# Attention, normalisation and a routed top-2 expert feed-forward layer

A Trainium2 kernel in raw Bass, and a series of changes to it. Each change is traced through the code, then its result is given.

The kernel runs attention over 32 batches in a software pipeline in which every engine walks the same `periods`, and GpSimd scatters normalised token rows, with gate and row index, into per-expert regions of the DRAM tensor `slots`. VectorE then builds `table`, which gives each of 39 tiles of 512 slots its start row and its expert. A second pipeline, `steps`, handles the tiles: the sync queue loads rows and weights, TensorE transposes and multiplies, ScalarE applies Gelu, and VectorE makes most of the high and low parts and the gated result. GpSimd adds that result to `out` by accumulating indirect DMAs. Many buffers are rings of two or four, and explicit counting semaphores order their use.

## The inputs

The reference program's inputs, by name, type and shape:

~~~text
L0_attn_x: float32 [32, 256, 128]
L0_attn_Wq: float32 [128, 128]
L0_attn_bq: float32 [128]
L0_attn_Wk: float32 [128, 128]
L0_attn_bk: float32 [128]
L0_attn_Wv: float32 [128, 1024]
L0_attn_bv: float32 [1024]
L0_attn_gamma: float32 [128]
L0_attn_beta: float32 [128]
L0_ffn_centroids: float32 [8, 128]
L0_ffn_W1: float32 [8, 128, 512]
L0_ffn_b1: float32 [8, 512]
L0_ffn_W2: float32 [8, 512, 128]
L0_ffn_b2: float32 [8, 128]
~~~

## The kernel

This version passes the check below. Parts that the changes do not touch are left out, as marked.

~~~python
from contextlib import ExitStack
import concourse.bass as bass
from concourse import mybir
ALU = mybir.AluOpType
ACT = mybir.ActivationFunctionType
AX = mybir.AxisListType
F32 = mybir.dt.float32
F32R = mybir.dt.float32r
BF16 = mybir.dt.bfloat16
I32 = mybir.dt.int32
P = 128
B, S, D = 32, 256, 128
H = 8
DK = D // H
EPS = 1e-5
TILES = B * S // P
PAIR = 2
RING = 4
M_ROW = 96
E = 8
DFF = 4 * D
FC = DFF // P
TOP_K = 2
SLOTS = 512
ROWS = B * S
REGION = ROWS + SLOTS
FFN_TILES = (ROWS * TOP_K + E * (SLOTS - 1)) // SLOTS
WIDTH = D + 2
def build(nc, x_in, Wq, bq, Wk, bk, Wv, bv, gamma, beta, cent, W1, b1, W2, b2, out):
    with ExitStack() as ctx:
        def sb(name, shape, dt=F32):
            return ctx.enter_context(nc.sbuf_tensor(name, shape, dt))
        def sem(name):
            return ctx.enter_context(nc.semaphore(name))
# ... lines 35 to 93 left out
        slot_f = sb("slot_f", [P, TOP_K, 4])
        slot_idx = [sb(f"slot_idx{n}", [P, TOP_K, 4], I32) for n in range(2)]
        e_desc_i = sb("e_desc_i", [P, E], I32)
        e_desc = sb("e_desc", [P, E])
        region_i = sb("region_i", [P, E], I32)
        region = sb("region", [P, E])
        token_i = sb("token_i", [P, 4], I32)
        token = sb("token", [P, 4])
        total = sb("total", [P, E])
        tiles_i = sb("tiles_i", [P, 2, E], I32)
        tiles_f = sb("tiles_f", [P, E])
        tiles_end = sb("tiles_end", [P, E])
        ones_e = sb("ones_e", [P, E])
        tile_i = sb("tile_i", [P, FFN_TILES], I32)
        tile_n = sb("tile_n", [P, FFN_TILES])
        passed = sb("passed", [P, FFN_TILES, E])
        passed_end = sb("passed_end", [P, FFN_TILES, E])
        tile_e = sb("tile_e", [P, FFN_TILES])
        tile_start = sb("tile_start", [P, FFN_TILES])
        tile_k = sb("tile_k", [P, FFN_TILES])
        tile_row = sb("tile_row", [P, FFN_TILES])
        table = sb("table", [P, FFN_TILES, 2], I32)
        pad_start = sb("pad_start", [P, E], I32)
        pad_rows = sb("pad_rows", [P, SLOTS // P, WIDTH])
        slots = nc.dram_tensor("slots", (E * REGION + SLOTS, WIDTH), F32).ap()
        b_all = sb("b_all", [P, E, FC + 1])
        b_cur = [sb(f"b_cur{n}", [P, FC + 1]) for n in range(4)]
        tick = [sb(f"tick{n}", [P, 1]) for n in range(2)]
        gate_row = [sb(f"gate_row{n}", [P, SLOTS // P, 2]) for n in range(4)]
        y_tile = [sb(f"y_tile{n}", [P, SLOTS // P, WIDTH]) for n in range(4)]
        ps_max = [ctx.enter_context(nc.psum_tensor(f"ps_max{n}", [P, 2, S], F32)) for n in range(2)]
        ps_st = [ctx.enter_context(nc.psum_tensor(f"ps_st{n}", [P, 2, 2, S], F32)) for n in range(2)]
        ps_av = ctx.enter_context(nc.psum_tensor("ps_av", [P, 2, S], F32))
        ps_misc = ctx.enter_context(nc.psum_tensor("ps_misc", [P, 512], F32))
        w_loaded = sem("w_loaded")
        w_ready = sem("w_ready")
        const_ready = sem("const_ready")
        zeros_ready = sem("zeros_ready")
        kzeros_ready = sem("kzeros_ready")
        ones_ready = sem("ones_ready")
        x_loaded = [sem(f"x_loaded{n}") for n in range(2)]
# ... lines 135 to 158 left out
        stored = sem("stored")
        x1_stored = sem("x1_stored")
        b_loaded = sem("b_loaded")
        tabling, table_ready = sem("tabling"), sem("table_ready")
        padded = sem("padded")
        y_loaded = [sem(f"y_loaded{n}") for n in range(4)]
        w1_loaded = [sem(f"w1_loaded{n}") for n in range(2)]
        w2_loaded = [sem(f"w2_loaded{n}") for n in range(2)]
        w1_hi_ready, w1_lo_ready = sem("w1_hi_ready"), sem("w1_lo_ready")
        w2_hi_ready, w2_lo_ready = sem("w2_hi_ready"), sem("w2_lo_ready")
        b_ready = sem("b_ready")
        yT2_psum, y_hi_ready, y_lo_ready = sem("yT2_psum"), sem("y_hi_ready"), sem("y_lo_ready")
        h_psum, h_f32_ready, h_hi_ready, h_lo_ready = sem("h_psum"), sem("h_f32_ready"), sem("h_hi_ready"), sem("h_lo_ready")
        o_psum, oT_ready, o_tok_psum, res_ready = sem("o_psum"), sem("oT_ready"), sem("o_tok_psum"), sem("res_ready")
        added = [sem(f"added{n}") for n in range(2)]
        ticked = sem("ticked")
        gate_row_ready = sem("gate_row_ready")
        cent_loaded = sem("cent_loaded")
        centT_psum, centT_ready = sem("centT_psum"), sem("centT_ready")
        iota_ready = sem("iota_ready")
        floats_ready = sem("floats_ready")
        route_const = sem("route_const")
        bn2_ready, mv2_ready = sem("bn2_ready"), sem("mv2_ready")
        var2_ready, rstd2_ready = sem("var2_ready"), sem("rstd2_ready")
        y_ready, y_copied = sem("y_ready"), sem("y_copied")
        yT_psum, yT_ready = sem("yT_psum"), sem("yT_ready")
        logits_ready, expn_ready = sem("logits_ready"), sem("expn_ready")
        gating = sem("gating")
        picked_ready = sem("picked_ready")
# ... lines 188 to 190 left out
        N_W = 8 * 16
        GATING = 26
        def wait(eng, s, value):
            if not isinstance(value, int) or value > 0:
                eng.wait_ge(s, value)
        class Period:
            def __init__(self, i, r):
                self.i, self.r, self.fixed = i, r, isinstance(i, int)
                self.odd = r % 2 == 1
            def batch(self, lag):
                o = self.r - lag
                b = self.i * 4 + o
                if self.fixed and not 0 <= b < B:
                    return None
                return b, self.i + o // 4, o % 4
            def pair(self, lead):
                o = self.r + lead
                assert o % 2 == 0
                n = self.i * 2 + o // 2
                if self.fixed and not 0 <= n < B // 2:
                    return None
                return n, (o // 2) % 2
        def same_parity(t, lead):
            return t.i + (t.r + lead) // 4
        def periods(eng, body):
            for j in range(-3, 12):
                body(Period(j // 4, j % 4))
            with eng.Fori(3, 7) as i:
                for r in range(4):
                    body(Period(i, r))
            for j in range(28, 42):
                body(Period(j // 4, j % 4))
        def cols(t, first, count):
            pattern = "p h t s -> p (h t s)" if len(t.shape) == 4 else "p h s -> p (h s)"
            return t[:].rearrange(pattern)[:, first * 512:(first + count) * 512]
        w1_raw = [cols(probs[0], n, 1) for n in range(2)]
        w2_raw = [cols(probs[0], 2 + n, 1) for n in range(2)]
        h_f32 = [cols(probs[1], n, 1) for n in range(2)]
        oT = [cols(probs[1], 2 + n, 1) for n in range(2)]
        res = [cols(probs[1], 4 + n, 1) for n in range(2)]
        w1_hi = [cols(q_stack[0], n, 1) for n in range(2)]
        w2_hi = [cols(q_stack[0], 2 + n, 1) for n in range(2)]
        w1_lo = [cols(q_stack[1], n, 1) for n in range(2)]
        w2_lo = [cols(q_stack[1], 2 + n, 1) for n in range(2)]
# ... lines 235 to 243 left out
            def __init__(self, i, r):
                self.i, self.r, self.fixed = i, r, isinstance(i, int)
            def tile(self, lead):
                o = self.r + lead
                n = self.i * 4 + o
                if self.fixed and not 0 <= n < FFN_TILES:
                    return None
                return n, self.i + o // 4, o % 4
        def steps(eng, body):
            last = (FFN_TILES - 3) // 4
            for t in range(-2, 4):
                body(Step(t // 4, t % 4))
            with eng.Fori(1, last) as i:
                for r in range(4):
                    body(Step(i, r))
            for t in range(4 * last, FFN_TILES + 2):
                body(Step(t // 4, t % 4))
        def since(n, back):
            return not isinstance(n, int) or n >= back
        def loads(i, r, ring):
            return 16 * (i + 1) if ring == 4 else 16 * (i * 2 + r // 2 + 1)
        block = ctx.enter_context(nc.Block())
        @block.sync
        def _(sp):
            xt = x_in.rearrange("b (c p) d -> p (b c) d", p=P)
            out_t = out.rearrange("b (c p) d -> p (b c) d", p=P)
            def load_x(n, par):
                sp.dma_start(X1[:, bass.ds(n * 4, 4), :], xt[:, bass.ds(n * 4, 4), :]).then_inc(x_loaded[par], 16)
            load_x(0, 0)
            sp.dma_start(gamma_c[:], gamma.rearrange("(p o) -> p o", o=1)).then_inc(w_loaded, 16)
# ... lines 274 to 281 left out
            def body(t):
                if not t.odd:
                    p = t.pair(4)
                    if p and not (t.fixed and p[0] < 2):
                        wait(sp, bn_ready, 4 * (p[0] - 1))
                        load_x(*p)
# ... lines 288 to 302 left out
                if nb:
                    b = nb[0]
                    wait(sp, x1_ready, b + 1)
                    sp.dma_start(out_t[:, bass.ds(b * 2, 2), :], X1[:, bass.ds(b * 2, 2), :]).then_inc(x1_stored, 16)
            sp.dma_start(cent_raw[:], cent).then_inc(cent_loaded, 16)
            for f in range(FC):
# ... lines 309 to 317 left out
                    sp.wait_ge(scattered[n][k], 64 * B // 4)
            sp.wait_ge(table_ready, 1)
            tiled = slots.rearrange("(c p) w -> p c w", p=P)
            sp.dma_start(tiled[:, E * REGION // P:, :], pad_rows[:]).then_inc(padded, 16)
            for e in range(E):
                start = sp.value_load(pad_start[0:1, e:e + 1], min_val=e * REGION, max_val=e * REGION + ROWS)
                sp.dma_start(slots[bass.ds(start, SLOTS), :].rearrange("(c p) w -> p c w", p=P),
                             pad_rows[:]).then_inc(padded, 16)
            def load(t):
                if t.tile(2):
                    n, i, r = t.tile(2)
                    e = sp.value_load(table[0:1, bass.ds(n, 1), 1:2].rearrange("p a b -> p (a b)"), min_val=0, max_val=E - 1)
                    row = sp.value_load(table[0:1, bass.ds(n, 1), 0:1].rearrange("p a b -> p (a b)"), min_val=0, max_val=E * REGION)
                    if not since(n, 1):
                        sp.wait_ge(padded, 16 * (E + 1))
                    if since(n, 4):
                        sp.wait_ge(yT2_psum, n - 3)
                        sp.wait_ge(gate_row_ready, n - 3)
                    sp.dma_start(y_tile[r][:], slots[bass.ds(row, SLOTS), :].rearrange("(c p) w -> p c w", p=P)).then_inc(y_loaded[r], 16)
                    if since(n, 2):
                        sp.wait_ge(w1_lo_ready, n - 1)
                    sp.dma_start(w1_raw[r % 2], W1[bass.ds(e, 1), :, :].rearrange("e d f -> d (e f)")).then_inc(w1_loaded[r % 2], 16)
                if t.tile(1):
                    n, i, r = t.tile(1)
                    e = sp.value_load(table[0:1, bass.ds(n, 1), 1:2].rearrange("p a b -> p (a b)"), min_val=0, max_val=E - 1)
                    if since(n, 2):
                        sp.wait_ge(w2_lo_ready, n - 1)
                    sp.dma_start(w2_raw[r % 2].rearrange("p (f d) -> p f d", f=FC),
                                 W2[bass.ds(e, 1), :, :].rearrange("e (f p) d -> p (e f) d", p=P)).then_inc(w2_loaded[r % 2], 16)
            steps(sp, load)
        @block.gpsimd
        def _(pool):
            pool.memset(minus_half[:], -0.5).then_inc(const_ready, 1)
            pool.memset(ident[:], 0.0).then_inc(const_ready, 1)
            for n in range(RING):
                pool.memset(k_stack[n][:].bitcast(F32), 0.0)
            for n in range(2):
                last = pool.memset(v_aug[n][:], 0.0)
            last.then_inc(kzeros_ready, 1)
            pool.wait_ge(kzeros_ready, 1)
            for n in range(RING):
                last = pool.memset(k_stack[n][M_ROW:M_ROW + 1, :, :].bitcast(F32), 1.0)
            last.then_inc(kzeros_ready, 1)
            pool.wait_ge(kzeros_ready, 2)
            for n in range(2):
                last = pool.memset(v_aug[n][:, :, :, DK:DK + 1], 1.0)
            last.then_inc(ones_ready, 1)
            pool.iota(e_desc_i[:], pattern=[[-1, E]], base=E, channel_multiplier=0).then_inc(iota_ready, 1)
            pool.iota(region_i[:], pattern=[[REGION, E]], base=0, channel_multiplier=0).then_inc(iota_ready, 1)
            pool.iota(token_i[:], pattern=[[P, 4]], base=0, channel_multiplier=1).then_inc(iota_ready, 1)
            pool.iota(tile_i[:], pattern=[[1, FFN_TILES]], base=0, channel_multiplier=0).then_inc(iota_ready, 1)
            pool.memset(ones_bf[:], 1.0).then_inc(route_const, 1)
            pool.memset(ones_e[:], 1.0).then_inc(route_const, 1)
            pool.memset(picked[:], 0.0).then_inc(route_const, 1)
            pool.memset(pad_rows[:], 0.0).then_inc(route_const, 1)
            pool.memset(tick[0][:], 0.0).then_inc(route_const, 1)
            pool.wait_ge(route_const, 5)
            pool.affine_select(out=before[:], in_=ones_bf[:], compare_op=ALU.is_gt, fill=0.0, base=0,
                               pattern=[[1, P]], channel_multiplier=-1).then_inc(route_const, 1)
            pool.memset(pad_rows[:, :, D + 1].bitcast(I32), 2 * ROWS).then_inc(route_const, 1)
            pool.wait_ge(const_ready, 2)
            pool.affine_select(out=ident[:], in_=ident[:], compare_op=ALU.not_equal, fill=1.0, base=0,
                               pattern=[[-1, P]], channel_multiplier=1).then_inc(const_ready, 1)
            def body(t):
                if t.odd:
                    p = t.pair(3)
                    if p:
                        n = p[0]
                        wait(pool, var_ready, n + 1)
# ... lines 387 to 392 left out
                if nb:
# ... lines 394 to 396 left out
                    pool.tensor_tensor(att_n[par][:], att[par][:, :, :, 0:DK],
                                       rden[par][:].unsqueeze(3).to_broadcast([P, 2, 8, DK]),
                                       ALU.mult).then_inc(att_n_ready, 1)
                    wait(pool, att_n_ready, b + 1)
                    xs = X1[:, bass.ds(b * 2, 2), :]
                    pool.tensor_tensor(xs, xs, att_n[par][:].rearrange("p g m d -> p g (m d)"),
                                       ALU.add).then_inc(x1_ready, 1)
                if pr:
                    n, par_s = pr
                    for c in range(4):
                        pool.indirect_dma_start(slots, bass.IndirectOffsetOnAxis(slot_idx[par_s][:, k, c:c + 1], 0),
                                                y_row[par_s][k][:, c, :], None).then_inc(scattered[par_s][k], 16)
                p = t.pair(-5) if t.odd else None
                if p:
                    n = p[0]
                    wait(pool, var2_ready, n + 1)
                    wait(pool, y_ready, n)
                    pool.tensor_tensor(rstd2[:], var2[:], minus_half[:], ALU.pow).then_inc(rstd2_ready, 1)
            periods(pool, body)
            out_rows = out.rearrange("b s d -> (b s) d")
            pool.wait_ge(table_ready, 1)
            pool.wait_ge(x1_stored, 16 * B)
            last_row = pool.to_reg(ROWS - 1)
            def expert(t):
                if t.tile(1):
                    n, i, r = t.tile(1)
                    e = pool.value_load(table[0:1, bass.ds(n, 1), 1:2].rearrange("p a b -> p (a b)"), min_val=0, max_val=E - 1)
                    if since(n, 4):
                        pool.wait_ge(oT_ready, n - 3)
                    pool.wait_ge(b_loaded, 16 * (FC + 1))
                    pool.tensor_copy(b_cur[r][:], b_all[:, bass.ds(e, 1), :].rearrange("p a b -> p (a b)")).then_inc(b_ready, 1)
                if t.tile(0):
                    n, i, r = t.tile(0)
                    pool.wait_ge(w2_hi_ready, n + 1)
                    if since(n, 2):
                        pool.wait_ge(o_psum, n - 1)
                    pool.tensor_tensor(w2_lo[r % 2], w2_raw[r % 2], w2_hi[r % 2].bitcast(F32), ALU.subtract).then_inc(w2_lo_ready, 1)
                if t.tile(-2):
                    n, i, r = t.tile(-2)
                    par = r % 2
                    pool.wait_ge(res_ready, n + 1)
                    if since(n, 1):
                        o = r - 1
                        pool.wait_ge(added[o % 2], 64 * ((i + o // 4) * 2 + (o % 4) // 2 + 1))
                    pool.wait_ge(gate_row_ready, n + 1)
                    if since(n, 1):
                        pool.wait_ge(ticked, n)
                    pool.tensor_tensor(tick[1][:], tick[0][:], tick[0][:], ALU.add).then_inc(ticked, 1)
                    for c in range(SLOTS // P):
                        pool.indirect_dma_start(
                            out_rows, bass.IndirectOffsetOnAxis(gate_row[r][:, c, 1:2].bitcast(I32), 0),
                            res[par][:, c * P:(c + 1) * P], None, bounds_check=last_row, oob_is_err=False,
                            compute_op=ALU.add).then_inc(added[par], 16)
            steps(pool, expert)
            pool.wait_ge(added[0], 64 * ((FFN_TILES + 1) // 2))
            pool.wait_ge(added[1], 64 * (FFN_TILES // 2))
        @block.scalar
        def _(act):
            act.wait_ge(w_loaded, N_W)
            act.wait_ge(centT_psum, 1)
            act.activation(centT[:], ps_misc[:, 0:E], ACT.Copy).then_inc(centT_ready, 1)
            act.activation(Wq_p[:].rearrange("p (d h) -> p d h", h=H),
                           Wq_raw[:].rearrange("p (h d) -> p d h", h=H), ACT.Copy).then_inc(w_ready, 1)
            act.activation(Wk_p[:].rearrange("p (d h) -> p d h", h=H),
                           Wk_raw[:].rearrange("p (h d) -> p d h", h=H), ACT.Copy).then_inc(w_ready, 1)
            def exps(t, hp):
                nb = t.batch(2)
                if nb:
                    b, bi, slot = nb
                    if hp == 0:
                        wait(act, av_done, 2 * b - 2)
                    wait(act, st_ready, 4 * b + hp + 1)
                    act.activation(probs[slot % 2][:, 2 * hp:2 * hp + 2, :, :], ps_st[hp % 2][:], ACT.Exp,
                                   scale=DK ** -0.5).then_inc(exp_done, 1)
            def body(t):
                nb = t.batch(1)
                if nb:
                    b, bi, slot = nb
                    par = slot % 2
                    wait(act, maxT_ready, b + 1)
                    if not (t.fixed and b < 2):
                        o = slot - 2
                        act.wait_ge(m_placed[o % 4], 16 * (bi + o // 4 + 1))
# ... lines 480 to 495 left out
                if pr:
# ... lines 497 to 499 left out
                    wait(act, y_ready, ny + 1)
                    if not (t.fixed and ny < 2):
                        act.wait_ge(scattered[py][1], 64 * same_parity(t, -7))
                    act.activation(y_row[py][1][:, :, 0:D], y_row[py][0][:, :, 0:D], ACT.Copy).then_inc(y_copied, 1)
                if p:
                    wait(act, q_proj, n + 1)
                    if not (t.fixed and n < 2):
                        for o in (t.r + 2 - 4, t.r + 2 - 3):
                            act.wait_ge(stack_placed[o % 4], 96 * (t.i + o // 4 + 1))
# ... lines 509 to 521 left out
            def hidden(t, f):
                if t.tile(0):
                    n, i, r = t.tile(0)
# ... lines 525 to 527 left out
                    act.wait_ge(h_psum, 4 * n + f + 1)
                    if not (t.fixed and 4 * n + f < 2):
                        act.wait_ge(h_lo_ready, 4 * n + f - 1)
                    act.activation(h_f32[f % 2], ps_h[f], ACT.Gelu, bias=b_cur[r][:, f:f + 1]).then_inc(h_f32_ready, 1)
                    if f == 0 and since(n, 2):
                        act.wait_ge(o_psum, n - 1)
                    act.activation(h_hi[par][f], ps_h[f], ACT.Gelu, bias=b_cur[r][:, f:f + 1]).then_inc(h_hi_ready, 1)
            def body_b(t):
                hidden(t, 0)
                hidden(t, 1)
                hidden(t, 2)
                if t.tile(1):
                    n, i, r = t.tile(1)
                    act.wait_ge(yT2_psum, n + 1)
                    act.activation(y_hi[r % 2], ps_y, ACT.Copy).then_inc(y_hi_ready, 1)
                hidden(t, 3)
            steps(act, body_b)
        @block.tensor
        def _(pe):
            pe.wait_ge(const_ready, 3)
            pe.wait_ge(cent_loaded, 16)
            pe.transpose(ps_misc[:, 0:E], cent_raw[:], ident[0:E, 0:E]).then_inc(centT_psum, 1)
            pe.wait_ge(centT_ready, 1)
            pe.wait_ge(ones_ready, 1)
            pe.wait_ge(w_ready, 4)
            pe.wait_ge(route_const, 7)
            def max_unit(t, k):
                nb = t.batch(0)
                if nb:
                    b, bi, slot = nb
                    if k == 0:
                        pe.wait_ge(stack_placed[slot], 96 * (bi + 1))
                    sc, hp = k // 4, k % 4
                    wait(pe, smax_reduced, 8 * b + k - 1)
                    for hh in range(2):
                        h = 2 * hp + hh
                        last = pe.matmul(ps_max[k % 2][:, hh, :], q_stack[slot][0:M_ROW, h, sc * P:(sc + 1) * P],
                                         k_stack[slot][0:M_ROW, h, :], start=True, stop=True)
                    last.then_inc(smax_ready, 1)
# ... lines 567 to 677 left out
            def three(o, w_hi, w_lo, x_hi, x_lo, start, stop):
                pe.matmul(o, w_hi, x_hi, start=start, stop=False)
                pe.matmul(o, w_lo, x_hi, start=False, stop=False)
                return pe.matmul(o, w_hi, x_lo, start=False, stop=stop)
            def body_b(t):
                for f in range(FC):
                    part = slice(f * P, (f + 1) * P)
                    if t.tile(0):
                        n, i, r = t.tile(0)
# ... lines 687 to 695 left out
                    if t.tile(-1):
                        n, i, r = t.tile(-1)
                        par = r % 2
                        if f == 0:
                            pe.wait_ge(w2_hi_ready, n + 1)
                            pe.wait_ge(w2_lo_ready, n + 1)
                            if since(n, 2):
                                pe.wait_ge(oT_ready, n - 1)
# ... lines 704 to 706 left out
                        if f == FC - 1:
                            last.then_inc(o_psum, 1)
                    if f == 1 and t.tile(-2):
                        n, i, r = t.tile(-2)
# ... lines 711 to 716 left out
                    if f == 1 and t.tile(1):
                        n, i, r = t.tile(1)
                        pe.wait_ge(y_loaded[r], loads(i, r, 4))
                        if since(n, 1):
                            pe.wait_ge(y_lo_ready, n)
                        for c in range(SLOTS // P):
                            last = pe.transpose(ps_y[:, c * P:(c + 1) * P], y_tile[r][:, c, 0:D], ident[:])
                        last.then_inc(yT2_psum, 1)
            steps(pe, body_b)
        @block.vector
        def _(dve):
# ... lines 728 to 734 left out
            dve.wait_ge(w_loaded, N_W)
            dve.tensor_reduce(Wv_s[:], Wv_raw[:].rearrange("p (n g) -> p n g", g=8), AX.X, ALU.add).then_inc(w_ready, 1)
            dve.tensor_reduce(bv_s[:], bv_raw[:].rearrange("p (n g) -> p n g", g=8), AX.X, ALU.add).then_inc(w_ready, 1)
            def reduce_unit(t, k):
                nb = t.batch(0)
                if nb:
                    b, bi, slot = nb
                    if k == 0:
                        wait(dve, maxT_ready, b - 1)
                    sc, hp = k // 4, k % 4
                    wait(dve, smax_ready, 8 * b + k + 1)
                    dve.tensor_reduce(row_max[slot % 2][:, sc, 2 * hp:2 * hp + 2], ps_max[k % 2][:], AX.X,
                                      ALU.max).then_inc(smax_reduced, 1)
            def split(n, par, src_ready, hi, lo, lo_ready, hi_ready, bias):
                wait(dve, hi_ready, n + 1)
                dve.scalar_tensor_tensor(out=lo[par][:], in0=ps_misc[:], scalar=bias[:, 0:1], in1=hi[par][:].bitcast(F32),
                                         op0=ALU.add, op1=ALU.subtract).then_inc(lo_ready, 1)
            def own(n, count):
                wait(dve, gating, GATING * n + count)
            def step(ins):
                ins.then_inc(gating, 1)
            def over_e(a):
                return a[:].unsqueeze(2).to_broadcast([P, 4, E])
            def tile_of(n, c):
                return X1[:, bass.ds(n * 4 + c, 1), :].rearrange("p o d -> p (o d)")
            def normalise_tokens(n):
                wait(dve, x1_ready, 2 * n + 2)
                for c in range(4):
                    dve.bn_stats(bn2[:, c, :], tile_of(n, c)).then_inc(bn2_ready, 1)
            def aggregate_tokens(n):
                for c in range(4):
                    last = dve.bn_aggr(mv2[:, c, :], bn2[:, c, :])
                last.then_inc(mv2_ready, 1)
                wait(dve, mv2_ready, n + 1)
                dve.tensor_scalar(var2[:], mv2[:, :, 1], EPS, None, ALU.add).then_inc(var2_ready, 1)
            def choose(n, par):
                desc = e_desc[:].unsqueeze(1).to_broadcast([P, 4, E])
# ... lines 772 to 792 left out
                wait(dve, rank_ready, n)
                dve.tensor_tensor(picked[:, 0:4, :], chosen[0][:], chosen[1][:], ALU.add).then_inc(picked_ready, 1)
                own(n, 15)
                step(dve.reciprocal(gate_rcp[:], gate_sum[:]))
# ... lines 797 to 803 left out
            def place(n, par, t):
# ... lines 805 to 808 left out
                own(n, 22)
                dve.tensor_tensor(fill[:], rank[:, 4, :], fill[:], ALU.add).then_inc(filled, 1)
                for k in range(TOP_K):
                    step(dve.tensor_tensor(slot_sel[k][:], slot_all[:], chosen[k][:], ALU.mult))
# ... lines 813 to 821 left out
            def body(t):
                for k in range(8):
# ... lines 824 to 853 left out
                    if k == 1 and t.odd and t.pair(3):
# ... lines 855 to 857 left out
                        for c in range(4):
                            dve.bn_stats(bn[:, c, :], X1[:, bass.ds(n * 4 + c, 1), :].rearrange("p o d -> p (o d)")).then_inc(bn_ready, 1)
                    if k == 2 and t.odd and t.pair(3):
                        n, par = t.pair(3)
# ... lines 862 to 864 left out
                        wait(dve, mv_ready, n + 1)
                        dve.tensor_scalar(var_e[:], mv[:, :, 1], 1.0 + EPS, EPS * EPS, ALU.mult, ALU.add).then_inc(var_ready, 1)
                    if k == 3 and t.batch(3):
                        b, bi, slot = t.batch(3)
# ... lines 869 to 882 left out
                    if k == 4 and t.odd and t.pair(-1):
# ... lines 884 to 886 left out
                        dve.tensor_tensor(v_aug[par][:, :, :, 0:DK],
                                          ps_misc[:].rearrange("p (c h d) -> p c h d", c=4, h=H),
                                          bv_s[:].rearrange("p (o h d) -> p o h d", o=1, h=H).to_broadcast([P, 4, H, DK]),
                                          ALU.add).then_inc(v_ready, 1)
            periods(dve, body)
            made = [0]
            def make(ins):
                made[0] += 1
                ins.then_inc(tabling, 1)
                dve.wait_ge(tabling, made[0])
            def over_tiles(a):
                return a[:].unsqueeze(1).to_broadcast([P, FFN_TILES, E])
            dve.wait_ge(filled, B // 2)
            make(dve.tensor_tensor(total[:], fill[:], region[:], ALU.subtract))
            make(dve.tensor_scalar(tiles_i[:, 0, :], total[:], float(SLOTS - 1), None, ALU.add))
            make(dve.tensor_scalar(tiles_i[:, 1, :], tiles_i[:, 0, :], SLOTS.bit_length() - 1, None, ALU.arith_shift_right))
            make(dve.tensor_copy(tiles_f[:], tiles_i[:, 1, :]))
            make(dve.tensor_tensor_scan(tiles_end[:], ones_e[:], tiles_f[:], 0.0, ALU.mult, ALU.add))
            make(dve.tensor_tensor(passed[:], over_tiles(tiles_end),
                                   tile_n[:].unsqueeze(2).to_broadcast([P, FFN_TILES, E]), ALU.is_le))
            make(dve.tensor_reduce(tile_e[:], passed[:], AX.X, ALU.add))
            make(dve.tensor_tensor(passed_end[:], passed[:], over_tiles(tiles_end), ALU.mult))
            make(dve.tensor_reduce(tile_start[:], passed_end[:], AX.X, ALU.max))
            make(dve.tensor_tensor(tile_k[:], tile_n[:], tile_start[:], ALU.subtract))
            make(dve.tensor_scalar(tile_start[:], tile_e[:], float(REGION), None, ALU.mult))
            make(dve.scalar_tensor_tensor(out=tile_row[:], in0=tile_k[:], scalar=float(SLOTS), in1=tile_start[:],
                                          op0=ALU.mult, op1=ALU.add))
            make(dve.tensor_scalar(table[:, :, 0], tile_row[:], float(E * REGION), None, ALU.min))
            make(dve.tensor_scalar(table[:, :, 1], tile_e[:], float(E - 1), None, ALU.min))
            dve.tensor_copy(pad_start[:], fill[:]).then_inc(table_ready, 1)
            dve.wait_ge(table_ready, 1)
            def lo_part(lo, x, hi, s):
                dve.tensor_tensor(lo, x, hi.bitcast(F32), ALU.subtract).then_inc(s, 1)
            def hi_part(hi, x, loaded, value, s):
                dve.wait_ge(loaded, value)
                dve.tensor_copy(hi, x).then_inc(s, 1)
            def body_b(t):
                if t.tile(-2):
                    n, i, r = t.tile(-2)
                    dve.wait_ge(o_psum, n + 1)
                    if since(n, 2):
                        dve.wait_ge(o_tok_psum, n - 1)
                    dve.tensor_scalar(oT[r % 2], ps_o[r % 2], b_cur[r][:, FC:FC + 1], None, ALU.add).then_inc(oT_ready, 1)
                for f in range(FC):
                    if t.tile(0):
                        n, i, r = t.tile(0)
                        dve.wait_ge(h_hi_ready, 4 * n + f + 1)
                        lo_part(h_lo[r % 2][f], h_f32[f % 2], h_hi[r % 2][f], h_lo_ready)
                    if f == 0 and t.tile(0):
                        n, i, r = t.tile(0)
                        hi_part(w2_hi[r % 2], w2_raw[r % 2], w2_loaded[r % 2], loads(i, r, 2), w2_hi_ready)
                    if f == 1 and t.tile(1):
                        n, i, r = t.tile(1)
                        if since(n, 4):
                            dve.wait_ge(added[r % 2], 64 * (i * 2 + r // 2 - 1))
                        dve.wait_ge(y_loaded[r], loads(i, r, 4))
                        dve.tensor_copy(gate_row[r][:, :, 0], y_tile[r][:, :, D])
                        dve.tensor_copy(gate_row[r][:, :, 1].bitcast(I32), y_tile[r][:, :, D + 1].bitcast(I32)).then_inc(gate_row_ready, 1)
                        hi_part(w1_hi[r % 2], w1_raw[r % 2], w1_loaded[r % 2], loads(i, r, 2), w1_hi_ready)
                    if f == 1 and t.tile(-2):
                        n, i, r = t.tile(-2)
                        dve.wait_ge(o_tok_psum, n + 1)
                        if since(n, 2):
                            dve.wait_ge(added[r % 2], 64 * (i * 2 + r // 2))
                        dve.tensor_tensor(res[r % 2].rearrange("p (c d) -> p c d", d=D),
                                          ps_t.rearrange("p (c d) -> p c d", d=D),
                                          gate_row[r][:, :, 0:1].to_broadcast([P, SLOTS // P, D]),
                                          ALU.mult).then_inc(res_ready, 1)
                    if f == 2 and t.tile(1):
                        n, i, r = t.tile(1)
                        dve.wait_ge(w1_hi_ready, n + 1)
                        lo_part(w1_lo[r % 2], w1_raw[r % 2], w1_hi[r % 2], w1_lo_ready)
                    if f == 2 and t.tile(1):
                        n, i, r = t.tile(1)
                        dve.wait_ge(y_hi_ready, n + 1)
                        lo_part(y_lo[r % 2], ps_y, y_hi[r % 2], y_lo_ready)
            steps(dve, body_b)
_INS = ['L0_attn_x', 'L0_attn_Wq', 'L0_attn_bq', 'L0_attn_Wk', 'L0_attn_bk', 'L0_attn_Wv', 'L0_attn_bv', 'L0_attn_gamma', 'L0_attn_beta',
        'L0_ffn_centroids', 'L0_ffn_W1', 'L0_ffn_b1', 'L0_ffn_W2', 'L0_ffn_b2']
def kernel(**inputs):
# ... lines 967 to 972 left out
    for name in _INS:
        a = _np.ascontiguousarray(inputs[name])
        arrays[f"in_{name}_dram"] = a
        args.append(nc.dram_tensor(f"in_{name}_dram", a.shape, _mybir.dt.from_np(a.dtype), kind="ExternalInput").ap())
    args.append(nc.dram_tensor("out_0_dram", (B, S, D), F32, kind="ExternalOutput").ap())
# ... lines 978 to 981 left out
~~~

## The check

Each version is built for the chip and then run in the instruction-level simulator with its race detector on. The run must end, and the outputs must be finite and agree with the reference within bounds. A version can fail by a data race (a PSUM bank conflict among them), a semaphore race, a deadlock, NaN or inf, wrong values, a read of memory that it has not written, or a refusal by the build. The simulator fills memory that was never written with NaN and refuses most reads of bytes that still belong to an earlier tile.

## Change 1, to the kernel above

~~~diff
--- before.py
+++ after.py
@@ -172,7 +172,6 @@
         o_psum, oT_ready, o_tok_psum, res_ready = sem("o_psum"), sem("oT_ready"), sem("o_tok_psum"), sem("res_ready")
         added = [sem(f"added{n}") for n in range(2)]
         ticked = sem("ticked")
-        gate_row_ready = sem("gate_row_ready")
         cent_loaded = sem("cent_loaded")
         centT_psum, centT_ready = sem("centT_psum"), sem("centT_ready")
         iota_ready = sem("iota_ready")
@@ -327,23 +326,22 @@
                 if t.tile(2):
                     n, i, r = t.tile(2)
                     e = sp.value_load(table[0:1, bass.ds(n, 1), 1:2].rearrange("p a b -> p (a b)"), min_val=0, max_val=E - 1)
-                    row = sp.value_load(table[0:1, bass.ds(n, 1), 0:1].rearrange("p a b -> p (a b)"), min_val=0, max_val=E * REGION)
-                    if not since(n, 1):
-                        sp.wait_ge(padded, 16 * (E + 1))
-                    if since(n, 4):
-                        sp.wait_ge(yT2_psum, n - 3)
-                        sp.wait_ge(gate_row_ready, n - 3)
-                    sp.dma_start(y_tile[r][:], slots[bass.ds(row, SLOTS), :].rearrange("(c p) w -> p c w", p=P)).then_inc(y_loaded[r], 16)
                     if since(n, 2):
                         sp.wait_ge(w1_lo_ready, n - 1)
                     sp.dma_start(w1_raw[r % 2], W1[bass.ds(e, 1), :, :].rearrange("e d f -> d (e f)")).then_inc(w1_loaded[r % 2], 16)
                 if t.tile(1):
                     n, i, r = t.tile(1)
                     e = sp.value_load(table[0:1, bass.ds(n, 1), 1:2].rearrange("p a b -> p (a b)"), min_val=0, max_val=E - 1)
+                    row = sp.value_load(table[0:1, bass.ds(n, 1), 0:1].rearrange("p a b -> p (a b)"), min_val=0, max_val=E * REGION)
                     if since(n, 2):
                         sp.wait_ge(w2_lo_ready, n - 1)
                     sp.dma_start(w2_raw[r % 2].rearrange("p (f d) -> p f d", f=FC),
                                  W2[bass.ds(e, 1), :, :].rearrange("e (f p) d -> p (e f) d", p=P)).then_inc(w2_loaded[r % 2], 16)
+                    if not since(n, 1):
+                        sp.wait_ge(padded, 16 * (E + 1))
+                    if since(n, 4):
+                        sp.wait_ge(added[r % 2], 64 * (i * 2 + r // 2 - 1))
+                    sp.dma_start(y_tile[r][:], slots[bass.ds(row, SLOTS), :].rearrange("(c p) w -> p c w", p=P)).then_inc(y_loaded[r], 16)
             steps(sp, load)
         @block.gpsimd
         def _(pool):
@@ -425,12 +423,6 @@
                         pool.wait_ge(oT_ready, n - 3)
                     pool.wait_ge(b_loaded, 16 * (FC + 1))
                     pool.tensor_copy(b_cur[r][:], b_all[:, bass.ds(e, 1), :].rearrange("p a b -> p (a b)")).then_inc(b_ready, 1)
-                if t.tile(0):
-                    n, i, r = t.tile(0)
-                    pool.wait_ge(w2_hi_ready, n + 1)
-                    if since(n, 2):
-                        pool.wait_ge(o_psum, n - 1)
-                    pool.tensor_tensor(w2_lo[r % 2], w2_raw[r % 2], w2_hi[r % 2].bitcast(F32), ALU.subtract).then_inc(w2_lo_ready, 1)
                 if t.tile(-2):
                     n, i, r = t.tile(-2)
                     par = r % 2
@@ -438,13 +430,12 @@
                     if since(n, 1):
                         o = r - 1
                         pool.wait_ge(added[o % 2], 64 * ((i + o // 4) * 2 + (o % 4) // 2 + 1))
-                    pool.wait_ge(gate_row_ready, n + 1)
                     if since(n, 1):
                         pool.wait_ge(ticked, n)
                     pool.tensor_tensor(tick[1][:], tick[0][:], tick[0][:], ALU.add).then_inc(ticked, 1)
                     for c in range(SLOTS // P):
                         pool.indirect_dma_start(
-                            out_rows, bass.IndirectOffsetOnAxis(gate_row[r][:, c, 1:2].bitcast(I32), 0),
+                            out_rows, bass.IndirectOffsetOnAxis(y_tile[r][:, c, D + 1:D + 2].bitcast(I32), 0),
                             res[par][:, c * P:(c + 1) * P], None, bounds_check=last_row, oob_is_err=False,
                             compute_op=ALU.add).then_inc(added[par], 16)
             steps(pool, expert)
@@ -935,13 +926,12 @@
                     if f == 0 and t.tile(0):
                         n, i, r = t.tile(0)
                         hi_part(w2_hi[r % 2], w2_raw[r % 2], w2_loaded[r % 2], loads(i, r, 2), w2_hi_ready)
+                    if f == 1 and t.tile(0):
+                        n, i, r = t.tile(0)
+                        dve.wait_ge(w2_hi_ready, n + 1)
+                        lo_part(w2_lo[r % 2], w2_raw[r % 2], w2_hi[r % 2], w2_lo_ready)
                     if f == 1 and t.tile(1):
                         n, i, r = t.tile(1)
-                        if since(n, 4):
-                            dve.wait_ge(added[r % 2], 64 * (i * 2 + r // 2 - 1))
-                        dve.wait_ge(y_loaded[r], loads(i, r, 4))
-                        dve.tensor_copy(gate_row[r][:, :, 0], y_tile[r][:, :, D])
-                        dve.tensor_copy(gate_row[r][:, :, 1].bitcast(I32), y_tile[r][:, :, D + 1].bitcast(I32)).then_inc(gate_row_ready, 1)
                         hi_part(w1_hi[r % 2], w1_raw[r % 2], w1_loaded[r % 2], loads(i, r, 2), w1_hi_ready)
                     if f == 1 and t.tile(-2):
                         n, i, r = t.tile(-2)
@@ -950,7 +940,7 @@
                             dve.wait_ge(added[r % 2], 64 * (i * 2 + r // 2))
                         dve.tensor_tensor(res[r % 2].rearrange("p (c d) -> p c d", d=D),
                                           ps_t.rearrange("p (c d) -> p c d", d=D),
-                                          gate_row[r][:, :, 0:1].to_broadcast([P, SLOTS // P, D]),
+                                          y_tile[r][:, :, D:D + 1].to_broadcast([P, SLOTS // P, D]),
                                           ALU.mult).then_inc(res_ready, 1)
                     if f == 2 and t.tile(1):
                         n, i, r = t.tile(1)
~~~

The change drops the `gate_row` copies so that the gating multiply and the scatter read `y_tile` directly, loads `y_tile` one step later behind `added`, and moves the `w2_lo` subtraction from GpSimd to VectorE. Two things are to be checked: whether every reader of `y_tile[r]` has finished before `load` refills it, and whether the waits of `load`, `expert` and `body_b` form no cycle.

`y_tile[r]` has three readers: TensorE's transposes, VectorE's multiplication into `res[r % 2]`, and the scatters' indices. For tile n >= 4 `load` waits for `added[r % 2]` at `64 * (i * 2 + r // 2 - 1)`: 64 for tile 4, 128 for tile 6. A tile adds 4 * 16 = 64, and GpSimd issues its scatters only after the previous tile's full count, so the value covers tile n - 4. Those scatters followed `res_ready`, hence the multiplication; before that VectorE had waited for `y_hi_ready`, which follows ScalarE's wait for `yT2_psum`. All three have finished.

At step t `load` waits for `w1_lo` of tile t, `w2_lo` of tile t - 1 and the scatters of tile t - 3, all made at step t - 1. That step consumes `w1_raw` of tile t and `w2_raw` of tile t - 1, issued at step t - 2, and `y_tile` of tile t, issued at step t - 1. Every wait of `load` thus points to an earlier step. At step t `expert` waits for `oT_ready` of tile t - 3, `res_ready` of tile t - 2 and the scatters of tile t - 3, none of which needs a later step of `load`. `w2_lo` for tile n overwrites tile n - 2's after VectorE's step opened with `o_psum` >= n - 1.

Verdict: it passes the check.

Result: the version passed the check.

## Change 2, to the kernel above

~~~diff
--- before.py
+++ after.py
@@ -438,7 +438,6 @@
                     if since(n, 1):
                         o = r - 1
                         pool.wait_ge(added[o % 2], 64 * ((i + o // 4) * 2 + (o % 4) // 2 + 1))
-                    pool.wait_ge(gate_row_ready, n + 1)
                     if since(n, 1):
                         pool.wait_ge(ticked, n)
                     pool.tensor_tensor(tick[1][:], tick[0][:], tick[0][:], ALU.add).then_inc(ticked, 1)
~~~

The change removes GpSimd's wait on `gate_row_ready` before the accumulating scatters, leaving its waits on `res_ready`, `added` and `ticked`. Two things are to be checked: whether `res_ready` at `n + 1` implies that the index copy into `gate_row[r]` for the same tile has completed, and whether `gate_row[r]` is not rewritten until the scatters that read its indices have finished.

VectorE fills `gate_row[r]` for tile n at step n - 1, in the `f == 1` branch of `t.tile(1)`; the second copy writes the indices. The multiplication that increments `res_ready` for tile n is in the branch of `t.tile(-2)`, at step n + 2, on the same engine. VectorE's queue is a strict FIFO, and the Trainium skill's page "VectorE: DVE Perf Modes" states that the drain after each op is no data-visibility fence, but that one intervening op removes a stale read. Between the two stand the `hi_part` into `w1_hi`, a wait for its `w1_hi_ready`, and the ops of further steps. `res_ready` at n + 1 therefore implies the index copy.

The next writer of `gate_row[r]` is tile n + 4. It first runs `dve.wait_ge(added[r % 2], 64 * (i * 2 + r // 2 - 1))`, which is 64 for tile 4 and 128 for tile 7. Four scatters of 16 give 64 per tile, and GpSimd waits for the previous tile's full count before issuing more, so that value means the scatters four tiles back have landed. The indices stay in place until then.

Verdict: it passes the check.

Result: the version passed the check.

## Change 3, to the kernel above

~~~diff
--- before.py
+++ after.py
@@ -550,7 +550,7 @@
             pe.wait_ge(centT_ready, 1)
             pe.wait_ge(ones_ready, 1)
             pe.wait_ge(w_ready, 4)
-            pe.wait_ge(route_const, 7)
+            pe.wait_ge(route_const, 6)
             def max_unit(t, k):
                 nb = t.batch(0)
                 if nb:
~~~

The change lowers the value of `route_const` for which TensorE waits before its main work from 7 to 6. Two things are to be checked: whether six increments guarantee that every constant TensorE reads, `before` included, is complete, and whether the last memset into `pad_rows` is still ordered before the DMAs on the sync queue that read `pad_rows`.

GpSimd increments `route_const` seven times: memsets of `ones_bf`, `ones_e`, `picked`, `pad_rows` and `tick[0]`, then the `affine_select` into `before`, then the memset of `pad_rows` column D + 1. `pool.wait_ge(route_const, 5)` stands after the fifth, so the sixth increment comes from one of the last two. The Trainium skill's page "GPSIMD Engine Reference" states that a core starts an instruction after finishing its share of the one in front, and that an instruction completes only when all eight cores are done. The memset therefore cannot complete before the `affine_select`. Six increments mean that `before` and the five earlier constants are complete.

The seventh covers the column of `pad_rows`, which the sync queue's padding DMAs read. Ahead of them that queue has run `wait(sp, x1_ready, b + 1)` in its `periods` loop. `x1_ready` is incremented by GpSimd's addition into `xs`, which follows the memset in the same queue, so by the same rule its completion on all cores implies the memset. The padding DMAs are also behind `table_ready`. Nothing there relied on TensorE's wait.

Verdict: it passes the check.

Result: the version passed the check.

## Change 4, to the kernel above

~~~diff
--- before.py
+++ after.py
@@ -444,7 +444,7 @@
                     pool.tensor_tensor(tick[1][:], tick[0][:], tick[0][:], ALU.add).then_inc(ticked, 1)
                     for c in range(SLOTS // P):
                         pool.indirect_dma_start(
-                            out_rows, bass.IndirectOffsetOnAxis(gate_row[r][:, c, 1:2].bitcast(I32), 0),
+                            out_rows, bass.IndirectOffsetOnAxis(y_tile[r][:, c, D + 1:D + 2].bitcast(I32), 0),
                             res[par][:, c * P:(c + 1) * P], None, bounds_check=last_row, oob_is_err=False,
                             compute_op=ALU.add).then_inc(added[par], 16)
             steps(pool, expert)
~~~

The change makes the accumulating scatter take its row indices from column `D + 1` of `y_tile[r]` instead of from `gate_row[r]`, with all waits as before. Two things are to be checked: whether the load of `y_tile[r]` for a tile four later waits until the scatters have read their indices, and whether GpSimd's waits order the tile's own `y_tile[r]` load before those reads.

`load` refills `y_tile[r]` for tile n >= 4 after `sp.wait_ge(yT2_psum, n - 3)` and `sp.wait_ge(gate_row_ready, n - 3)`. For tile 4 both values are 1. Tile 0's transposes and its `gate_row` copies, which meet them, belong to step -1. The sync queue's two preceding waits, at step 1, are `w1_lo_ready` >= 2 and `w2_lo_ready` >= 1, which VectorE and GpSimd supply at step 0. So tile 4's load into `y_tile[0]` can be issued once step 0's work is done.

Tile 0's scatters now read `y_tile[r][:, c, D + 1:D + 2]` in the branch of `t.tile(-2)`, at step 2, after `res_ready` >= 1. No wait of the load names `added`, so the DMA write of tile 4 and this index read are unordered. Rows of tile 0 can be added at tile 4's token positions, on a chip as well.

The second place holds: GpSimd waits for `gate_row_ready` at n + 1, and VectorE made that increment after waiting for the tile's own `y_loaded[r]`. The refill is a data race on `y_tile`.

Verdict: it fails with a data race.

Result: the version failed with a data race.

~~~text
RaceCondition: Single-core race (core 0)
READ(y_tile0) without proper synchronization with prior op WRITE(y_tile0) that updates y_loaded0 to 32, but this READ only waited on y_loaded0 >= 16. The prior op is SDMA packets on HWDGE queue of SP (qSPDynamicHW) engines 0,1,2,3,4,5,6,7,8,9,10,11,12,13,14,15 (#274 on engine 0).
Prior Instruction I-731 :  SP DMACopy out=[dt.float32@y_tile0_set:[[520, 128], [130, 4], [1, 130]], R64[SP_bcreg0_lo:SP_bcreg0_hi]] in=[dt.float32@slots_set:R[SP_tmp_729][[130, 128], [16640, 4], [1, 130]], R64[SP_bcreg0_lo:SP_bcreg0_hi]] queue=qSPDynamicHW mode=Copy oob_is_err=True cce_op=AluOpType.bypass single_packet=False ant_dge_precooked=True  update:S[y_loaded0]+=16
[cut]
~~~
